# A change to a kernel

A Trainium2 kernel in Tile for eight cores. Each change is traced through the code before it is run; then its result is given, and at the end why.

## The inputs

From the reference program:

~~~python
kernel_name = 'mk_seq_preln_d1_jaxref_r8_11cc29'
~~~

The reference program's inputs, by name, type and shape, before any split over the cores:

~~~text
L0_attn_x: bfloat16 [4, 256, 512]
L0_attn_in_proj_w: bfloat16 [18560, 512]
L0_attn_conv_w: bfloat16 [10240, 1, 4]
L0_attn_conv_b: bfloat16 [10240]
L0_attn_dt_bias: bfloat16 [128]
L0_attn_A_log: bfloat16 [128]
L0_attn_D: bfloat16 [128]
L0_attn_norm_w: bfloat16 [8192]
L0_attn_out_proj_w: bfloat16 [512, 8192]
L0_ffn_w1: bfloat16 [1792, 512]
L0_ffn_w1_scale: bfloat16 [14, 4]
L0_ffn_w3: bfloat16 [1792, 512]
L0_ffn_w3_scale: bfloat16 [14, 4]
L0_ffn_w2: bfloat16 [512, 1792]
L0_ffn_w2_scale: bfloat16 [4, 14]
~~~

## The kernel

This version passes the check below.

~~~python
import numpy as np
import ml_dtypes
import concourse.bass as bass
import concourse.tile as tile
from concourse import mybir
BF = mybir.dt.bfloat16
F32 = mybir.dt.float32
ACT = mybir.ActivationFunctionType
ALU = mybir.AluOpType
ENG = mybir.EngineType
GROUPS = [list(range(8))]
def input_shard_spec():
    ab = ("core_a", "core_b")
    abh = ("core_a", "core_b", "hbm")
    return {
        "L0_attn_dt_bias": (abh,),
        "L0_attn_A_log": (abh,),
        "L0_attn_D": (abh,),
        "L0_attn_norm_w": (abh,),
        "L0_attn_out_proj_w": (None, abh),
        "L0_ffn_w1": ("hbm", ab),
        "L0_ffn_w1_scale": ("hbm", ab),
        "L0_ffn_w3": ("hbm", ab),
        "L0_ffn_w3_scale": ("hbm", ab),
        "L0_ffn_w2": (ab, "hbm"),
        "L0_ffn_w2_scale": (ab, "hbm"),
    }
def kernel(tc, ins, outs):
    from contextlib import ExitStack
    nc = tc.nc
    V, S, PE, G, SY = nc.vector, nc.scalar, nc.tensor, nc.gpsimd, nc.sync
    x = ins["L0_attn_x"].rearrange("b (z p) d -> p (b z) d", p=128)
    w_in = ins["L0_attn_in_proj_w"]
    out = outs[0]
    es = ExitStack()
    with es:
        cst = es.enter_context(tc.tile_pool(name="cst", bufs=1))
        wk = es.enter_context(tc.tile_pool(name="wk", bufs=2))
        dr = es.enter_context(tc.tile_pool(name="dr", bufs=1, space=bass.MemoryType.DRAM))
        ps = es.enter_context(tc.tile_pool(name="ps", bufs=1, space=bass.MemoryType.PSUM))
        es.enter_context(tc.manual_schedule(engines={ENG.Activation, ENG.PE, ENG.DVE, ENG.Pool}))
        cnt = {}
        def mm(shape, dt, name):
            return ps.tile(shape, dt, name=name, tag="mm", bufs=5)
        pid = nc.partition_id()
        idn = np.zeros((128, 192), dtype=np.float32)
        idn[:, 0:128] = np.eye(128)
        idn[0:64, 128:192] = np.eye(64)
        idn[64:128, 128:192] = np.eye(64)
        ident_d = nc.inline_tensor(idn.astype(ml_dtypes.bfloat16), name="ident_c")
        cm = np.zeros((128, 896), dtype=np.float32)
        cm[:, 0:128] = np.triu(np.ones((128, 128)))
        cm[0, 128:192] = 1
        cm[1, 192:256] = 1
        for r in range(8):
            for p in range(16):
                for t in range(6):
                    cm[16 * r + p, 256 + 96 * t + 16 * t + p] = 1
                for t in range(2):
                    cm[16 * r + p, 832 + 32 * t + 16 * t + p] = 1
        cm_d = nc.inline_tensor(cm.astype(ml_dtypes.bfloat16), name="cm_c")
        idf_d = nc.inline_tensor(np.eye(16, dtype=np.float32), name="idf_c")
        xa = cst.tile([128, 8, 512], BF, name="xa")
        SY.dma_start(out=xa[:, 0:2, :], in_=x[:, 0:2, :])
        idt = cst.tile([128, 192], BF, name="idt")
        G.dma_start(out=idt[:], in_=ident_d[:, :])
        ident, ident2 = idt[:, 0:128], idt[:, 128:192]
        wn = cst.tile([128, 18, 512], BF, name="wn")
        S.dma_start(out=wn[:, 0:2, :], in_=w_in[16384:18432].rearrange("(n g p) d -> g p n d", n=2, g=8)[bass.ds(pid, 1)].rearrange("g p n d -> (g p) n d"))
        wn_dt = cst.tile([16, 512], BF, name="wn_dt")
        S.dma_start(out=wn_dt[:], in_=w_in[bass.ds(pid * 16 + 18432, 16), :])
        SY.dma_start(out=xa[:, 2:4, :], in_=x[:, 2:4, :])
        cwr = cst.tile([64, 128, 4], BF, name="cwr")
        cwd = ins["L0_attn_conv_w"].rearrange("(n p) o k -> n p (o k)", p=128)
        cwh = ins["L0_attn_conv_w"].rearrange("(j a p) o k -> j a p (o k)", a=2, p=128)
        for a in range(2):
            S.dma_start(out=cwr[32 * a : 32 * a + 1], in_=cwd[bass.ds(pid + (64 + 8 * a), 1), :, :])
            S.dma_start(out=cwr[32 * a + 1 : 32 * a + 5], in_=cwh[bass.ds(pid * 4, 4), a])
        rows = cst.tile([20, 128], BF, name="rows")
        V.memset(rows[:], 0.0)
        cb = ins["L0_attn_conv_b"]
        G.dma_start(out=rows[8:10, :], in_=cb[8192:10240].rearrange("(a g q) -> g a q", a=2, g=8)[bass.ds(pid, 1)].rearrange("g a q -> (g a) q"))
        G.dma_start(out=rows[10:18, :], in_=cb.rearrange("(n p) -> n p", p=128)[bass.ds(pid * 8, 8), :])
        for i, nm in enumerate(("dt_bias", "A_log")):
            G.dma_start(out=rows[18 + i : 19 + i, 0:16], in_=ins[f"L0_attn_{nm}"].rearrange("(o h) -> o h", o=1))
        G.dma_start(out=rows[0:8, :], in_=ins["L0_attn_norm_w"].rearrange("(n p) -> n p", p=128))
        def ld_w(t0, n, base):
            SY.dma_start(out=wn[:, t0 : t0 + n, :], in_=w_in[bass.ds(pid * 1024 + base, 128 * n), :].rearrange("(n p) d -> p n d", p=128))
        ld_w(2, 2, 8192)
        ld_w(4, 2, 8192 + 256)
        ld_w(6, 2, 8192 + 512)
        ld_w(8, 2, 8192 + 768)
        ld_w(10, 4, 0)
        ld_w(14, 4, 512)
        cmt = cst.tile([128, 896], BF, name="cmt")
        SY.dma_start(out=cmt[:], in_=cm_d[:, :])
        SY.dma_start(out=xa[:, 4:8, :], in_=x[:, 4:8, :])
        d28 = cst.tile([2, 8], BF, name="d28")
        SY.dma_start(out=d28[:], in_=ins["L0_attn_D"].rearrange("(c h) -> h c", h=2))
        idf = cst.tile([16, 16], F32, name="idf")
        SY.dma_start(out=idf[:], in_=idf_d[:, :])
        nhalf = cst.tile([128, 1], F32, name="nhalf")
        G.memset(nhalf[:], -0.5)
        zer = cst.tile([128, 256], BF, name="zer")
        V.memset(zer[:], 1.0)
        ones = cst.tile([128, 1], BF, name="ones")
        G.memset(ones[:], 1.0)
        hps = [cst.tile([128, 2, 260], BF, name=f"hp{i}") for i in range(5)]
        for t in hps:
            G.memset(t[:, :, 0:4], 0.0)
        wdtT = cst.tile([128, 4, 16], BF, name="wdtT")
        def rsqrt_eps(dst, src, mul):
            n, p = dst.shape[1], dst.shape[0]
            tmp = wk.tile([128, 8], F32, name="rs_tmp", bufs=3)
            V.tensor_scalar(out=tmp[0:p, 0:n], in0=src, scalar1=mul, scalar2=1e-5, op0=ALU.mult, op1=ALU.add)
            G.tensor_tensor(out=dst, in0=tmp[0:p, 0:n], in1=nhalf[0:p, 0:1].to_broadcast([p, n]), op=ALU.pow)
        xnT, lnst = {}, {}
        def stat_z(b, z):
            if z == 0:
                lnst[b] = (wk.tile([128, 2, 2], F32, name="mv"), wk.tile([128, 2], F32, name="ln_rs"))
            mv, rs = lnst[b]
            st = wk.tile([128, 6], F32, name="bn_st")
            V.bn_stats(out=st[:], in_=xa[:, 2 * b + z, :])
            V.bn_aggr(out=mv[:, z, :], in_=st[:])
            if z == 1:
                rsqrt_eps(rs[:], mv[:, :, 1], 1.0)
        def ln_stat(b):
            stat_z(b, 0)
            stat_z(b, 1)
        xns = {}
        def ln_n(b):
            mv, rs = lnst[b]
            xns[b] = []
            for z in range(2):
                xn = wk.tile([128, 512], BF, name="xn")
                V.tensor_scalar(out=xn[:], in0=xa[:, 2 * b + z, :], scalar1=mv[:, z, 0:1], scalar2=rs[:, z : z + 1], op0=ALU.subtract, op1=ALU.mult)
                xns[b].append(xn)
        def ln_t(b):
            xT = wk.tile([128, 4, 256], BF, name="xT", bufs=3)
            pt = mm([128, 4, 256], BF, "ptx")
            for z in range(2):
                for k in range(4):
                    PE.transpose(pt[:, k, 128 * z : 128 * z + 128], xns[b][z][:, 128 * k : 128 * k + 128], ident)
            if b % 2:
                S.copy(out=xT[:], in_=pt[:])
            else:
                V.tensor_copy(out=xT[:], in_=pt[:])
            xnT[b] = xT
        WT = cst.tile([128, 4, 2304], BF, name="WT")
        def wtrans(e2, eng):
            pt = mm([128, 4, 256], BF, "ptw")
            for k in range(4):
                for e in range(2):
                    if e2 < 5:
                        o_ = pt[:, k, :].rearrange("p (e a q) -> p a e q", e=2, a=2)[:, e]
                    else:
                        o_ = pt[:, k, 128 * e : 128 * e + 128]
                    PE.transpose(o_, wn[:, 2 * e2 + e, 128 * k : 128 * k + 128], ident)
            if eng is S:
                S.copy(out=WT[:, :, 256 * e2 : 256 * e2 + 256], in_=pt[:])
            else:
                V.tensor_copy(out=WT[:, :, 256 * e2 : 256 * e2 + 256], in_=pt[:])
        warm = mm([128, 256], F32, "warm")
        for i in range(30):
            PE.matmul(warm[:], lhsT=zer[:, 0:128], rhs=zer[:], start=True, stop=True)
        stat_z(0, 0)
        stat_z(0, 1)
        stat_z(1, 0)
        ln_n(0)
        stat_z(1, 1)
        ln_t(0)
        wtrans(0, S)
        ptd = mm([128, 4, 16], BF, "ptd")
        for k in range(4):
            PE.transpose(ptd[:, k, :], wn_dt[:, 128 * k : 128 * k + 128], idt[0:16, 0:16])
        V.tensor_copy(out=wdtT[:], in_=ptd[:])
        wtrans(1, V)
        ptr = mm([128, 68], BF, "ptr")
        for k in range(4):
            for a in range(2):
                for e in range(2):
                    c0 = 20 + 12 * k + 6 * e
                    PE.transpose(ptr[64 * a : 64 * a + 64, c0 : c0 + 5], cwr[32 * a : 32 * a + 5, 64 * e : 64 * e + 64, k], idt[32 * a : 32 * a + 5, 32 * a : 32 * a + 5])
        PE.transpose(ptr[:, 0:20], rows[:], idt[0:20, 0:20])
        par = cst.tile([128, 68], F32, name="par")
        V.tensor_copy(out=par[:, 0:20], in_=ptr[:, 0:20])
        V.tensor_copy(out=par[:, 20:68].rearrange("p (n j) -> p n j", j=6)[:, :, 0:5], in_=ptr[:, 20:68].rearrange("p (n j) -> p n j", j=6)[:, :, 0:5])
        dgw = cst.tile([128, 10, 4, 64], BF, name="dgw")
        def mk_dgw(c):
            V.tensor_tensor(out=dgw[:, c], in0=ident2.unsqueeze(1).to_broadcast([128, 4, 64]),
                            in1=par[:, 20 + 6 * (c % 2) + c // 2 : 68 : 12].unsqueeze(2).to_broadcast([128, 4, 64]), op=ALU.mult)
        Acol = cst.tile([16, 1], F32, name="Acol")
        S.activation(Acol[:], par[0:16, 19:20], ACT.Exp)
        V.tensor_scalar(out=Acol[:], in0=Acol[:], scalar1=-1.0, scalar2=None, op0=ALU.mult)
        tri = cmt[:, 0:128]
        dtts, asums, Acs, ads, ALs = {}, {}, {}, {}, {}
        def dt_mm(b):
            pd = mm([16, 256], F32, "pd")
            for k in range(4):
                PE.matmul(pd[:], lhsT=wdtT[:, k, :], rhs=xnT[b][:, k, :], start=(k == 0), stop=(k == 3))
            dt_ = wk.tile([16, 256], F32, name="dt_", bufs=2)
            S.activation(dt_[:], pd[:], ACT.Softplus, bias=par[0:16, 18:19])
            Acs[b] = dt_
        def dt_a(b):
            dt_ = Acs[b]
            V.tensor_scalar(out=dt_[:], in0=dt_[:], scalar1=0.0, scalar2=100.0, op0=ALU.max, op1=ALU.min)
            dtb = wk.tile([16, 256], BF, name="dtb", bufs=2)
            V.tensor_copy(out=dtb[:], in_=dt_[:])
            V.tensor_scalar(out=dt_[:], in0=dt_[:], scalar1=Acol[:, 0:1], scalar2=None, op0=ALU.mult)
            Ac = wk.tile([16, 256], F32, name="Ac", bufs=2)
            V.tensor_tensor_scan(out=Ac[:], data0=zer[0:16, :], data1=dt_[:], initial=0.0, op0=ALU.mult, op1=ALU.add)
            ad = dr.tile([16, 256], F32, name=f"ad{b}")
            SY.dma_start(out=ad[:], in_=Ac[:])
            ads[b] = ad
            Acs[b] = (dtb, Ac)
        def dt_b(b):
            dtb, Ac = Acs[b]
            pdt = mm([128, 2, 16], BF, "pdt")
            pas = mm([128, 2, 16], F32, "pas")
            for tb in range(2):
                PE.transpose(pdt[:, tb, :], dtb[:, 128 * tb : 128 * tb + 128], idt[0:16, 0:16])
            for tb in range(2):
                PE.transpose(pas[:, tb, :], Ac[:, 128 * tb : 128 * tb + 128], idf[:])
            dtt = wk.tile([128, 2, 16], BF, name="dtt")
            V.tensor_copy(out=dtt[:], in_=pdt[:])
            dtts[b] = dtt
            asum = wk.tile([128, 2, 16], F32, name="asum")
            V.tensor_copy(out=asum[:], in_=pas[:])
            asums[b] = asum
        def al_dma(b):
            ALs[b] = []
            for q in range(2):
                al = cst.tile([128, 8, 256], F32, name=f"AL{q}_{b}", tag=f"AL{q}")
                SY.dma_start(out=al[:], in_=ads[b][8 * q : 8 * q + 8, :].partition_broadcast(128))
                ALs[b].append(al)
        hsTs, sgs, xchs = {}, {}, {}
        hpb = {}
        def proj(b, c0):
            pp = mm([128, 2, 256], F32, "pp")
            for i in range(2):
                c = c0 + i
                for k in range(4):
                    PE.matmul(pp[:, i, :], lhsT=WT[:, k, 128 * c : 128 * c + 128], rhs=xnT[b][:, k, :], start=(k == 0 and i == 0), stop=(k == 3), skip_group_check=True)
            return pp
        def a_proj(b, j):
            pp = proj(b, 2 * j)
            hp = hps[cnt.setdefault("hp", 0) % 5]
            cnt["hp"] += 1
            hpb[j] = hp
            if b == 0 and j % 2 == 0:
                V.tensor_copy(out=hp[:, :, 4:260], in_=pp[:])
            else:
                S.copy(out=hp[:, :, 4:260], in_=pp[:])
        def a_conv(b, js):
            hsT = hsTs[b]
            pcs = [ps.tile([128, 2, 256], F32, name=f"pc{a}", tag=f"pc{a}", bufs=1) for a in range(2)]
            for i, j in enumerate(js):
                for k in range(4):
                    for e in range(2):
                        for a in range(2):
                            PE.matmul(pcs[a][64 * e : 64 * e + 64, i, :], lhsT=dgw[64 * a : 64 * a + 64, 2 * j + e, k, :],
                                      rhs=hpb[j][64 * a : 64 * a + 64, e, 1 + k : 257 + k], start=(k == 0 and i == 0), stop=(k == 3), skip_group_check=True)
            for i, j in enumerate(js):
                for a in range(2):
                    c = 2 * j + a
                    S.activation(hsT[:, c, :], pcs[a][:, i, :], ACT.Silu, bias=par[:, 8 + c : 9 + c])
        def g_tile(b, j):
            pp = proj(b, 10 + 2 * j)
            S.activation(sgs[b][:, 2 * j : 2 * j + 2, :], pp[:], ACT.Silu)
        def xch_half(b, z):
            if z == 0:
                xchs[b] = wk.tile([128, 2, 16, 64], BF, name="xch", bufs=2)
            xch = xchs[b]
            pt = mm([128, 16, 64], BF, "ptx2")
            ptf = pt[:].rearrange("p h d -> p (h d)")
            for c in range(8):
                PE.transpose(ptf[:, 128 * c : 128 * c + 128], hsTs[b][:, 2 + c, 128 * z : 128 * z + 128], ident)
            V.tensor_tensor(out=xch[:, z], in0=pt[:], in1=dtts[b][:, z, :].unsqueeze(2).to_broadcast([128, 16, 64]), op=ALU.mult)
        def a_thunks(b):
            hsTs[b] = wk.tile([128, 10, 256], BF, name="hsT")
            sgs[b] = wk.tile([128, 8, 256], BF, name="sg")
            d = {f"P{j}": (lambda j=j: a_proj(b, j)) for j in range(5)}
            d.update(C01=lambda: a_conv(b, (0, 1)), C23=lambda: a_conv(b, (2, 3)), C4=lambda: a_conv(b, (4,)))
            d.update({f"G{j}": (lambda j=j: g_tile(b, j)) for j in range(4)})
            d.update({f"X{z}": (lambda z=z: xch_half(b, z)) for z in range(2)})
            return d
        def go(d, names):
            for n_ in names.split():
                d[n_]()
        A = {0: a_thunks(0)}
        a0 = A[0]
        mk_dgw(0)
        mk_dgw(1)
        dt_mm(0)
        go(a0, "P0")
        wtrans(2, S)
        mk_dgw(2)
        mk_dgw(3)
        go(a0, "P1")
        ln_n(1)
        dt_a(0)
        wtrans(3, V)
        go(a0, "P2")
        ln_t(1)
        go(a0, "C01")
        dt_b(0)
        al_dma(0)
        dt_mm(1)
        wtrans(4, S)
        mk_dgw(4)
        mk_dgw(5)
        go(a0, "P3")
        wtrans(5, V)
        mk_dgw(6)
        mk_dgw(7)
        go(a0, "P4")
        dt_a(1)
        go(a0, "C23")
        wtrans(6, S)
        mk_dgw(8)
        mk_dgw(9)
        go(a0, "G0")
        wtrans(7, V)
        go(a0, "G1 C4")
        wtrans(8, S)
        dt_b(1)
        go(a0, "G2 G3")
        won = cst.tile([128, 4, 1024], BF, name="won")
        SY.dma_start(out=won[:], in_=ins["L0_attn_out_proj_w"].rearrange("(n p) i -> p n i", p=128))
        w1a = cst.tile([128, 4, 128], BF, name="w1a")
        w1b = cst.tile([128, 3, 128], BF, name="w1b")
        w3n = cst.tile([128, 7, 128], BF, name="w3n")
        w2n = cst.tile([128, 7, 128], BF, name="w2n")
        w1v = ins["L0_ffn_w1"].rearrange("(n p) d -> p n d", p=128)
        SY.dma_start(out=w1a[:], in_=w1v[:, 0:4, :])
        SY.dma_start(out=w1b[:], in_=w1v[:, 4:7, :])
        SY.dma_start(out=w3n[:], in_=ins["L0_ffn_w3"].rearrange("(n p) d -> p n d", p=128))
        SY.dma_start(out=w2n[:], in_=ins["L0_ffn_w2"].rearrange("o (n f) -> o n f", n=7))
        scl = cst.tile([128, 3, 7], BF, name="scl")
        for i, nm in enumerate(("w1", "w3", "w2")):
            SY.dma_start(out=scl[:, i, :], in_=ins[f"L0_ffn_{nm}_scale"].rearrange("a b -> (a b)").partition_broadcast(128))
        NT, T0 = (6, 2), (0, 6)
        xo = [cst.tile([16 * NT[h], 512], BF, name=f"xo{h}") for h in range(2)]
        xr = ins["L0_attn_x"].rearrange("b (z r p) d -> (b z) r p d", z=2, r=8)
        for t in range(8):
            h, u = (0, t) if t < 6 else (1, t - 6)
            SY.dma_start(out=xo[h][16 * u : 16 * u + 16, :], in_=xr[t, bass.ds(pid, 1), :, :].rearrange("r p d -> (r p) d"))
        pdc = mm([128, 8], F32, "pdc")
        PE.matmul(pdc[:], lhsT=cmt[0:2, 128:256], rhs=d28[:], start=True, stop=True)
        dcol = cst.tile([128, 8], F32, name="dcol")
        V.tensor_copy(out=dcol[:], in_=pdc[:])
        dgD = cst.tile([128, 8, 128], BF, name="dgD")
        WoT = cst.tile([128, 8, 512], BF, name="WoT")
        F3 = cst.tile([128, 8, 896], BF, name="F3")
        F2X = cst.tile([128, 7168], BF, name="F2X", tag="wn")
        F2 = F2X[:, 0:7168].rearrange("p (r f) -> p r f", r=8)
        fl = lambda t: t[:].rearrange("p j f -> p (j f)")
        def prep_wo(c):
            pt = mm([128, 512], BF, "pto")
            for o in range(4):
                PE.transpose(pt[:, 128 * o : 128 * o + 128], won[:, o, 128 * c : 128 * c + 128], ident)
            if c >= 6:
                S.activation(WoT[:, c, :], pt[:], ACT.Copy, scale=par[:, c : c + 1])
            else:
                V.tensor_scalar(out=WoT[:, c, :], in0=pt[:], scalar1=par[:, c : c + 1], scalar2=None, op0=ALU.mult)
        def prep_dgd(c0, c1):
            for c in range(c0, c1):
                G.tensor_scalar(out=dgD[:, c, :], in0=ident, scalar1=dcol[:, c : c + 1], scalar2=None, op0=ALU.mult)
        def prep_t(i):
            pt = mm([128, 7, 128], BF, "ptf")
            srcs = ((w1a, 0, 4), (w1b, 4, 7)) if i == 0 else (((w3n, w2n)[i - 1], 0, 7),)
            for t, j0, j1 in srcs:
                for j in range(j0, j1):
                    PE.transpose(pt[:, j, :], t[:, j - j0, :], ident)
            for t, j0, j1 in srcs:
                V.tensor_tensor(out=t[:], in0=pt[:, j0:j1, :], in1=scl[:, i, j0:j1].unsqueeze(2).to_broadcast([128, j1 - j0, 128]), op=ALU.mult)
        F1 = []
        def gather(*pairs):
            with tc.collective(replica_groups=GROUPS, shared_outs=[p[0] for p in pairs], sems=1) as cc:
                (recv,) = cc.sems
                n = sum(cc.remote_dma_broadcast_einops(d_, fl(t), remote_sem=recv, repeat="R p f -> S p R f") for d_, t in pairs)
                cc.wait_inc(recv, n, acquire=[p[0] for p in pairs])
        def prep_f32():
            gather((F3[:], w3n), (F2, w2n))
        def prep_f1():
            F1.append(cst.tile([128, 8, 512], BF, name="F1a", tag="xa"))
            F1.append(cst.tile([128, 8, 384], BF, name="F1b", tag="won"))
            gather((F1[0][:], w1a), (F1[1][:], w1b))
        M0s, M1s = {}, {}
        def e_thunks(b):
            hsT = hsTs[b]
            d = {}
            cb0 = wk.tile([128, 256], BF, name="cb0")
            cb1 = wk.tile([128, 128], BF, name="cb1")
            M0 = [wk.tile([128, 8, 256], BF, name="M0", bufs=2) for _ in range(2)]
            M1 = [wk.tile([128, 8, 128], BF, name="M1", bufs=2) for _ in range(2)]
            M0s[b], M1s[b] = M0, M1
            asum = asums[b]
            Ds = {}
            def cb():
                pcb = mm([128, 384], F32, "pcb")
                PE.matmul(pcb[:, 0:256], lhsT=hsT[:, 0, 0:128], rhs=hsT[:, 1, :], start=True, stop=True, skip_group_check=True)
                PE.matmul(pcb[:, 256:384], lhsT=hsT[:, 0, 128:256], rhs=hsT[:, 1, 128:256], start=False, stop=True, skip_group_check=True)
                V.tensor_tensor(out=cb0[:, 0:128], in0=pcb[:, 0:128], in1=tri, op=ALU.mult)
                V.tensor_copy(out=cb0[:, 128:256], in_=pcb[:, 128:256])
                V.tensor_tensor(out=cb1[:], in0=pcb[:, 256:384], in1=tri, op=ALU.mult)
            def sub(u):
                if u > 5:
                    return
                q, i = divmod(u, 3)
                l0, sb = (0 if i == 0 else 128), (1 if i == 2 else 0)
                if u == 4 and b == 3:
                    dw = cst.tile([128, 2, 8, 128], F32, name="dw", tag="WT")
                    Ds[4], Ds[5] = dw[:, 0], dw[:, 1]
                elif not (u == 5 and b == 3):
                    Ds[u] = wk.tile([128, 8, 128], F32, name="Dt", bufs=4)
                D = Ds[u]
                G.tensor_tensor(out=D[:], in0=ALs[b][q][:, :, l0 : l0 + 128],
                                in1=asum[:, sb, 8 * q : 8 * q + 8].unsqueeze(2).to_broadcast([128, 8, 128]), op=ALU.subtract)
            def mul(o_, c_, w):
                V.tensor_tensor(out=o_, in0=o_, in1=c_.unsqueeze(1).to_broadcast([128, 8, w]), op=ALU.mult)
            def clamp(u):
                V.tensor_scalar(out=Ds[u][:], in0=Ds[u][:], scalar1=0.0, scalar2=None, op0=ALU.min)
            def e_(u):
                q, i = divmod(u, 3)
                o_ = (M0[q][:, :, 0:128], M0[q][:, :, 128:256], M1[q][:])[i]
                S.activation(o_, Ds[u][:], ACT.Exp)
                if b < 3:
                    sub(u + 4)
            d["CB"] = cb
            d.update({f"D{u}": (lambda u=u: sub(u)) for u in range(6)})
            d.update({f"K{u}": (lambda u=u: clamp(u)) for u in (0, 2, 3, 5)})
            for q in range(2):
                d[f"M0{q}"] = lambda q=q: mul(M0[q][:], cb0[:], 256)
                d[f"M1{q}"] = lambda q=q: mul(M1[q][:], cb1[:], 128)
            d.update({f"E{u}": (lambda u=u: e_(u)) for u in range(6)})
            return d
        yrs = {}
        def y_thunks(b):
            hsT, sg, xch = hsTs[b], sgs[b], xchs[b]
            M0, M1 = M0s[b], M1s[b]
            g = sg
            pss = ps.tile([128, 2], F32, name="pss", tag="pss", bufs=1)
            def ss_mm(cp, g2):
                for i in range(2):
                    c = 2 * cp + i
                    for tb in range(2):
                        PE.matmul(pss[:, tb : tb + 1], lhsT=g2[:, i, 128 * tb : 128 * tb + 128], rhs=ones[:], start=(c == 0 and tb == 0), stop=(c == 7), skip_group_check=True)
            g2s = {}
            def y_(cp):
                py = ps.tile([128, 2, 256], F32, name="py", tag=f"pc{cp % 2}", bufs=1)
                pe_d = b >= 2
                for i in range(2 if pe_d else 0):
                    c = 2 * cp + i
                    for hh in range(2):
                        PE.matmul(py[64 * hh : 64 * hh + 64, i, :], lhsT=dgD[:, c, 64 * hh : 64 * hh + 64], rhs=hsT[:, 2 + c, :], start=(i == 0), stop=False, skip_group_check=True)
                for i in range(2):
                    c = 2 * cp + i
                    for hh in range(2):
                        h = 2 * c + hh
                        PE.matmul(py[64 * hh : 64 * hh + 64, i, :], lhsT=xch[:, 0, h, :], rhs=M0[h // 8][:, h % 8, :], start=(not pe_d and i == 0), stop=False, skip_group_check=True)
                    for hh in range(2):
                        h = 2 * c + hh
                        PE.matmul(py[64 * hh : 64 * hh + 64, i, 128:256], lhsT=xch[:, 1, h, :], rhs=M1[h // 8][:, h % 8, :], start=False, stop=(i == 1), skip_group_check=True)
                gc = g[:, 2 * cp : 2 * cp + 2, :]
                if pe_d:
                    V.tensor_tensor(out=gc, in0=py[:], in1=sg[:, 2 * cp : 2 * cp + 2, :], op=ALU.mult)
                else:
                    yd = wk.tile([128, 2, 256], BF, name="yd", bufs=1)
                    for i in range(2):
                        c = 2 * cp + i
                        V.scalar_tensor_tensor(out=yd[:, i, :], in0=hsT[:, 2 + c, :], scalar=dcol[:, c : c + 1], in1=py[:, i, :], op0=ALU.mult, op1=ALU.add)
                    V.tensor_tensor(out=gc, in0=yd[:], in1=sg[:, 2 * cp : 2 * cp + 2, :], op=ALU.mult)
                g2 = wk.tile([128, 2, 256], BF, name="g2", bufs=2)
                V.tensor_tensor(out=g2[:], in0=gc, in1=gc, op=ALU.mult)
                g2s[cp] = g2
            ysend = wk.tile([128, 2, 512], BF, name="ysend", bufs=1)
            rstd = wk.tile([128, 2], F32, name="rstd")
            def s_(cp):
                ss_mm(cp, g2s[cp])
                if cp == 3:
                    rsqrt_eps(rstd[:], pss[:], 1.0 / 1024.0)
            def o_(tb):
                po = mm([128, 512], F32, "po")
                for c in range(8):
                    PE.matmul(po[:], lhsT=g[:, c, 128 * tb : 128 * tb + 128], rhs=WoT[:, c, :], start=(c == 0), stop=(c == 7))
                pos[tb] = po
            def v_(tb):
                V.tensor_scalar(out=ysend[:, tb, :], in0=pos[tb][:], scalar1=rstd[:, tb : tb + 1], scalar2=None, op0=ALU.mult)
            def send():
                yrt = cst.tile([128, 2, 512], BF, name=f"yr{b}")
                yr = yrt[:]
                with tc.collective(replica_groups=GROUPS, shared_outs=[yr], sems=1) as cc:
                    (recv,) = cc.sems
                    inc = cc.remote_dma_broadcast_einops(
                        yr.rearrange("q z f -> q (z f)").rearrange_multi_partition("(R p) f -> R p f", R=8),
                        ysend[:].rearrange("q z f -> q (z f)").rearrange_multi_partition("(S p) f -> S p f", S=8),
                        remote_sem=recv, rearrange="R S p f -> S R p f")
                    cc.wait_inc(recv, inc, acquire=[yr])
                yrs[b] = yr
            d = {f"Y{i}": (lambda i=i: y_(i)) for i in range(4)}
            d.update({f"S{i}": (lambda i=i: s_(i)) for i in range(4)})
            pos = {}
            d.update({f"O{i}": (lambda i=i: o_(i)) for i in range(2)})
            d.update({f"V{i}": (lambda i=i: v_(i)) for i in range(2)})
            d["SEND"] = send
            return d
        osl = out.rearrange("b (z r p) d -> (b z) p r d", z=2, r=8)
        def ffn_gen(part):
            nt = NT[part]
            T = 16 * nt
            px = mm([T, 512], F32, "px")
            PE.matmul(px[:], lhsT=idt[0:T, 0:T], rhs=xo[part][:], start=True, stop=False)
            for u in range(nt):
                t = T0[part] + u
                c0 = 256 + 96 * u if part == 0 else 832 + 32 * u
                PE.matmul(px[:], lhsT=cmt[:, c0 : c0 + T], rhs=yrs[t // 2][:, t % 2, :], start=False, stop=(u == nt - 1))
            st = wk.tile([128, 6], F32, name="bn_st")
            V.bn_stats(out=st[0:T], in_=px[:])
            mv = wk.tile([128, 2], F32, name="mv2")
            V.bn_aggr(out=mv[0:T], in_=st[0:T])
            rs = wk.tile([128, 2], F32, name="ln_rs")
            rsqrt_eps(rs[0:T, 0:1], mv[0:T, 1:2], 1.0)
            x2 = cst.tile([128, 512], F32, name="x2a", tag="AL1") if part == 0 else wk.tile([128, 512], F32, name="x2b", bufs=1)
            V.tensor_copy(out=x2[0:T], in_=px[:])
            yield
            xn = wk.tile([128, 512], BF, name="xn")
            V.tensor_scalar(out=xn[0:T], in0=x2[0:T], scalar1=mv[0:T, 0:1], scalar2=rs[0:T, 0:1], op0=ALU.subtract, op1=ALU.mult)
            yield
            ptx = mm([128, 4, T], BF, "ptx")
            for k in range(4):
                PE.transpose(ptx[:, k, :], xn[0:T, 128 * k : 128 * k + 128], idt[0:T, 0:T])
            x2T = wk.tile([128, 4, T], BF, name=f"x2T{part}", bufs=1)
            V.tensor_copy(out=x2T[:], in_=ptx[:])
            yield
            hT = wk.tile([128, 14, T], BF, name=f"hT{part}", tag=f"hT{part % 2}", bufs=1)
            for (a0, a1) in (((0, 5), (5, 10), (10, 14)), ((0, 7), (7, 14)))[part]:
                n = a1 - a0
                pg = mm([128, n, T], F32, "pg")
                pu = mm([128, n, T], F32, "pu")
                for p_ in (pg, pu):
                    for j in range(n):
                        fh, fj = divmod(a0 + j, 7)
                        for k in range(4):
                            if p_ is pu:
                                lw = F3[:, 2 * k + fh, 128 * fj : 128 * fj + 128]
                            elif fj < 4:
                                lw = F1[0][:, 2 * k + fh, 128 * fj : 128 * fj + 128]
                            else:
                                lw = F1[1][:, 2 * k + fh, 128 * (fj - 4) : 128 * (fj - 4) + 128]
                            PE.matmul(p_[:, j, :], lhsT=lw, rhs=x2T[:, k, :], start=(j == 0 and k == 0), stop=(k == 3), skip_group_check=True)
                sgl = wk.tile([128, 512], BF, name="sgl")
                sv = sgl[:, 0 : n * T].rearrange("p (n t) -> p n t", n=n)
                S.activation(sv, pg[:], ACT.Silu)
                V.tensor_tensor(out=hT[:, a0:a1, :], in0=pu[:], in1=sv, op=ALU.mult)
                yield
            om = cst.tile([T, 512], BF, name=f"om{part}", tag=("wn_dt", "cwr")[part % 2])
            pf = mm([128, 4, T], F32, "pf")
            for o in range(4):
                for fb in range(14):
                    PE.matmul(pf[:, o, :], lhsT=F2[:, 2 * o + fb // 7, 128 * (fb % 7) : 128 * (fb % 7) + 128], rhs=hT[:, fb, :], start=(o == 0 and fb == 0), stop=(fb == 13), skip_group_check=True)
            yT = wk.tile([128, 4, T], BF, name=f"yT{part}", bufs=1)
            V.tensor_copy(out=yT[:], in_=pf[:])
            yield
            pfo = mm([T, 512], F32, "pfo")
            for o in range(4):
                PE.matmul(pfo[:, 128 * o : 128 * o + 128], lhsT=yT[:, o, :], rhs=ident, start=(o == 0), stop=True, skip_group_check=True)
            V.tensor_tensor(out=om[:], in0=pfo[:], in1=x2[0:T], op=ALU.add)
            oall = cst.tile([T, 8, 512], BF, name=f"oall{part}", tag=("WT", "AL0")[part])
            with tc.collective(replica_groups=GROUPS, shared_outs=[oall[:]], sems=1) as cc:
                (recv,) = cc.sems
                inc = cc.remote_dma_broadcast_einops(oall[:], om[:], remote_sem=recv, repeat="R p f -> S p R f")
                cc.wait_inc(recv, inc, acquire=[oall[:]])
            for u in range(nt):
                SY.dma_start(out=osl[T0[part] + u], in_=oall[16 * u : 16 * u + 16, :, :])
            yield
        def seq(names, *ds):
            for n_ in names.split():
                for d in ds:
                    if n_ in d:
                        d[n_]()
                        break
                else:
                    raise KeyError(n_)
        wo = {f"W{c}": (lambda c=c: prep_wo(c)) for c in range(8)}
        wo.update({f"F{i}": (lambda i=i: prep_t(i)) for i in range(3)})
        E = {}
        A[1] = a_thunks(1)
        E[0] = e_thunks(0)
        misc = {"L2": lambda: ln_stat(2), "L3": lambda: ln_stat(3), "N2": lambda: ln_n(2), "N3": lambda: ln_n(3), "T2": lambda: ln_t(2), "T3": lambda: ln_t(3)}
        seq("D0 D1 D2 L2 D3 CB P0 K0 X0 E0 P1 X1 N2 E1 K2 P2 W0 E2 P3 K3 M00 T2 W1 E3 W2 K5 P4 E4 L3 M10 W3 E5", misc, {k_: a0[k_] for k_ in ("X0", "X1")}, E[0], A[1], wo)
        al_dma(1)
        E[1] = e_thunks(1)
        seq("C01 W4 G0 N3 CB W5 C23 D0 G1 D1 T3 D2", A[1], E[1], wo, misc)
        seq("M01 M11", E[0])
        seq("K0 G2 F1 C4 D3 F2 G3 X0 K2 X1 K3", A[1], E[1], wo, misc)
        prep_f32()
        dt_mm(2)
        dt_mm(3)
        ffn = [ffn_gen(p) for p in range(2)]
        def nx(p, n=1):
            for _ in range(n):
                next(ffn[p], None)
        for b in (1, 2):
            A[b + 1] = a_thunks(b + 1)
            ex = dict(wo)
            ex["AL"] = lambda: al_dma(b + 1)
            ex["DG0"] = lambda: prep_dgd(0, 4)
            ex["DG1"] = lambda: prep_dgd(4, 8)
            ex["A2"] = lambda: dt_a(2)
            seq("Y0 E0 P0 Y1 A2 E1 P1 AL DG0 Y2 S0 W6 E2 P2 M00 Y3 S1 W7 E3 P3 K5 M10 E4 P4 O0 S2 S3 V0 E5 O1 V1 SEND" if b == 1 else
                "Y0 E0 P0 Y1 E1 P1 AL DG1 Y2 S0 E2 P2 M00 Y3 S1 E3 P3 K5 M10 E4 P4 O0 S2 S3 V0 E5 O1 V1 SEND", A[b + 1], E[b], y_thunks(b - 1), ex)
            if b == 1:
                dt_a(3)
                dt_b(2)
            E[b + 1] = e_thunks(b + 1)
            go(A[b + 1], "C01")
            go(E[b], "M01 M11")
            if b == 1:
                seq("D0 D1 G0 CB C23 D2 D3 K0 F0 G1 C4 G2", A[2], E[2], wo)
                dt_b(3)
                seq("K2 G3 X0 K3 X1", A[2], E[2], wo)
                prep_f1()
            else:
                seq("D0 D1 G0 CB C23 D2 D3 K0 G1 C4 G2 K2 G3 D4 D5 X0 K3 X1", A[3], E[3])
        seq("E0 Y0 E1 Y1 E2 Y2 S0 E3 M00 Y3 S1 K5 E4 S2 O0 S3 M10 E5 V0 M01 O1 V1 SEND M11", E[3], y_thunks(2))
        Y3 = y_thunks(3)
        go(Y3, "Y0 Y1 Y2 S0 Y3 S1 S2")
        nx(0)
        go(Y3, "S3 O0 V0")
        nx(0)
        go(Y3, "O1 V1 SEND")
        nx(0, 3)
        nx(1)
        nx(0, 2)
        nx(1, 1)
        nx(0, 9)
        nx(1, 9)
~~~

## The check

Each version is built for the chip and then run in the instruction-level simulator with its race detector on. The run must end, and the outputs must be finite and agree with the reference within bounds. A version can fail by a data race, a semaphore race, a deadlock, NaN or inf, wrong values, a read of memory that it has not written, or a refusal by the build. The simulator fills memory that was never written with NaN and refuses most reads of bytes that still belong to an earlier tile. Tile gives a tile its slot at its first write; tiles of one tag take their slots in the order in which the code first writes them, while other ready work may be reordered; a deadlock over slots is found when the kernel is built.

## Change 1, to the kernel above

~~~diff
--- before.py
+++ after.py
@@ -392,11 +392,18 @@
             d = {}
             cb0 = wk.tile([128, 256], BF, name="cb0")
             cb1 = wk.tile([128, 128], BF, name="cb1")
-            M0 = [wk.tile([128, 8, 256], BF, name="M0", bufs=2) for _ in range(2)]
-            M1 = [wk.tile([128, 8, 128], BF, name="M1", bufs=2) for _ in range(2)]
+            if b == 3:
+                big = cst.tile([128, 4, 8, 256], BF, name="big", tag="WT")
+                M0 = [big[:, 2 + q] for q in range(2)]
+                M1 = [wk.tile([128, 8, 128], BF, name="M1l", tag="xT", bufs=3) for q in range(2)]
+            else:
+                M0 = [wk.tile([128, 8, 256], BF, name="M0", bufs=2) for _ in range(2)]
+                M1 = [wk.tile([128, 8, 128], BF, name="M1", bufs=2) for _ in range(2)]
             M0s[b], M1s[b] = M0, M1
             asum = asums[b]
             Ds = {}
+            if b == 3:
+                wide = big[:, 0:2].bitcast(F32)
             def cb():
                 pcb = mm([128, 384], F32, "pcb")
                 PE.matmul(pcb[:, 0:256], lhsT=hsT[:, 0, 0:128], rhs=hsT[:, 1, :], start=True, stop=True, skip_group_check=True)
@@ -409,10 +416,9 @@
                     return
                 q, i = divmod(u, 3)
                 l0, sb = (0 if i == 0 else 128), (1 if i == 2 else 0)
-                if u == 4 and b == 3:
-                    dw = cst.tile([128, 2, 8, 128], F32, name="dw", tag="WT")
-                    Ds[4], Ds[5] = dw[:, 0], dw[:, 1]
-                elif not (u == 5 and b == 3):
+                if u >= 4 and b == 3:
+                    Ds[u] = wide[:, u - 4]
+                else:
                     Ds[u] = wk.tile([128, 8, 128], F32, name="Dt", bufs=4)
                 D = Ds[u]
                 G.tensor_tensor(out=D[:], in0=ALs[b][q][:, :, l0 : l0 + 128],
@@ -480,12 +486,15 @@
                 ss_mm(cp, g2s[cp])
                 if cp == 3:
                     rsqrt_eps(rstd[:], pss[:], 1.0 / 1024.0)
-            def o_(tb):
-                po = mm([128, 512], F32, "po")
-                for c in range(8):
-                    PE.matmul(po[:], lhsT=g[:, c, 128 * tb : 128 * tb + 128], rhs=WoT[:, c, :], start=(c == 0), stop=(c == 7))
-                pos[tb] = po
+            def o_(tb, c0=0, c1=8):
+                if c0 == 0:
+                    pos[tb] = mm([128, 512], F32, "po")
+                for c in range(c0, c1):
+                    PE.matmul(pos[tb][:], lhsT=g[:, c, 128 * tb : 128 * tb + 128], rhs=WoT[:, c, :], start=(c == 0), stop=(c == 7))
             def v_(tb):
+                if b == 3 and tb:
+                    S.activation(ysend[:, tb, :], pos[tb][:], ACT.Copy, scale=rstd[:, tb : tb + 1])
+                    return
                 V.tensor_scalar(out=ysend[:, tb, :], in0=pos[tb][:], scalar1=rstd[:, tb : tb + 1], scalar2=None, op0=ALU.mult)
             def send():
                 yrt = cst.tile([128, 2, 512], BF, name=f"yr{b}")
@@ -502,6 +511,7 @@
             d.update({f"S{i}": (lambda i=i: s_(i)) for i in range(4)})
             pos = {}
             d.update({f"O{i}": (lambda i=i: o_(i)) for i in range(2)})
+            d.update({f"O{i}{z}": (lambda i=i, z=z: o_(i, 4 * z, 4 * z + 4)) for i in range(2) for z in range(2)})
             d.update({f"V{i}": (lambda i=i: v_(i)) for i in range(2)})
             d["SEND"] = send
             return d
@@ -557,8 +567,11 @@
             om = cst.tile([T, 512], BF, name=f"om{part}", tag=("wn_dt", "cwr")[part % 2])
             pf = mm([128, 4, T], F32, "pf")
             for o in range(4):
-                for fb in range(14):
-                    PE.matmul(pf[:, o, :], lhsT=F2[:, 2 * o + fb // 7, 128 * (fb % 7) : 128 * (fb % 7) + 128], rhs=hT[:, fb, :], start=(o == 0 and fb == 0), stop=(fb == 13), skip_group_check=True)
+                for fb in range(a0):
+                    PE.matmul(pf[:, o, :], lhsT=F2[:, 2 * o + fb // 7, 128 * (fb % 7) : 128 * (fb % 7) + 128], rhs=hT[:, fb, :], start=(o == 0 and fb == 0), stop=False, skip_group_check=True)
+            for o in range(4):
+                for fb in range(a0, 14):
+                    PE.matmul(pf[:, o, :], lhsT=F2[:, 2 * o + fb // 7, 128 * (fb % 7) : 128 * (fb % 7) + 128], rhs=hT[:, fb, :], start=False, stop=(fb == 13), skip_group_check=True)
             yT = wk.tile([128, 4, T], BF, name=f"yT{part}", bufs=1)
             V.tensor_copy(out=yT[:], in_=pf[:])
             yield
@@ -622,17 +635,20 @@
                 seq("K2 G3 X0 K3 X1", A[2], E[2], wo)
                 prep_f1()
             else:
-                seq("D0 D1 G0 CB C23 D2 D3 K0 G1 C4 G2 K2 G3 D4 D5 X0 K3 X1", A[3], E[3])
-        seq("E0 Y0 E1 Y1 E2 Y2 S0 E3 M00 Y3 S1 K5 E4 S2 O0 S3 M10 E5 V0 M01 O1 V1 SEND M11", E[3], y_thunks(2))
+                Y2 = y_thunks(2)
+                seq("D0 D1 G0 CB Y0 Y1 C23 D2 D3 K0 G1 C4 G2 K2 G3 D4 D5 X0 K3 Y2 X1 Y3", A[3], E[3], Y2)
+        go(E[3], "E0 E1 E2 E3 E4 K5 E5")
+        go(Y2, "S0 S1 S2 O0 S3")
+        go(E[3], "M00 M10")
+        go(Y2, "V0 O1")
         Y3 = y_thunks(3)
-        go(Y3, "Y0 Y1 Y2 S0 Y3 S1 S2")
+        go(Y3, "Y0 Y1")
+        go(Y2, "V1 SEND")
+        go(E[3], "M01 M11")
+        go(Y3, "O00 S0 O10 S1 Y2 Y3 S2 O01 S3 O11 V0 V1 SEND")
+        nx(0, 5)
+        nx(1)
         nx(0)
-        go(Y3, "S3 O0 V0")
-        nx(0)
-        go(Y3, "O1 V1 SEND")
-        nx(0, 3)
         nx(1)
-        nx(0, 2)
-        nx(1, 1)
         nx(0, 9)
         nx(1, 9)
~~~

### Trace

1. The diff, hunk by hunk.
- Hunk 1: for `b == 3`, `big` [128,4,8,256] BF takes tag "WT". `M0[q]` is `big[:, 2+q]`, `M1` moves to tag "xT" (bufs=3), and `wide` is `big[:, 0:2]` as F32.
- Hunk 2: `sub(4)` and `sub(5)` for b=3 write `wide[:, 0]` and `wide[:, 1]` instead of `dw`.
- Hunk 3: `o_` takes a column range. `v_(1)` for b=3 moves to ScalarE.
- Hunk 4: names O00, O01, O10, O11 are added.
- Hunk 5: the `pf` accumulation is split at `a0`.
- Hunk 6: Y(2) moves into the b==2 pass and the tail is reordered (tags pc0, pc1, g2, pss, mm).

2. Size of `big`. 4·8·256·2 = 16384 bytes per partition; `WT` is 4·2304·2 = 18432, so the slot does not grow. `M1l` is 8·128·2 = 2048 and `xT` is 4·256·2 = 2048. Space closes.

3. Do the views overlap? `big[:, 0:2]` covers bytes 0–8191, which as F32 is [128,2,8,128], so `wide[:, 0]` is bytes 0–4095 and `wide[:, 1]` 4096–8191. `M0[0]` is 8192–12287 and `M0[1]` 12288–16383. E4 reads `wide[:, 0]` and writes `M0[1][:, :, 128:256]`, which is disjoint. Offsets are multiples of 4, so fp32 alignment holds. The `bitcast` method itself does not occur in the earlier lines; its last dimension is contiguous here and halves cleanly.

4. Is WT overwritten while still read? `big` is created before C01 and the G tiles of A[3], but the slot is taken at the first write. That write is D4 on Pool: "... G2 K2 G3 D4 D5 ...". G3 is the last `proj` on WT, so D4 waits only on earlier work. E0 comes after D4. `oall0` is the third WT tile; its peers' writes come after all Y(3) matmuls in program order, through `shared_outs=[oall[:]]`. Closed.

5. Tag xT. Tiles in first-write order are xT0, xT1, xT2, xT3, M1l, M1l on 3 slots. xT3 follows xT0. The M1l writes are E2 and E5, after "G3" of A[3], so xT1, xT2 and xT3 have all had their last reads. No wait points forward.

6. g2 has bufs=2, while the new order runs Y0, Y1, Y2 and Y3 of batch 2 before S0. Does VectorE stall for ever? V at Y2 writes the third g2 and needs the first released by `ss_mm(0)`, a PE reader later in the code. PE's stream from there is Y2 matmuls, X1 transposes, Y3 matmuls, S0. Each must run without V passing Y2's g2 write.
- X1's PSUM tile: mm order is G0, pcb, G1, G2, G3, X0, X1 on 5 slots, so X0 and X1 need the slots of two earlier tiles, likely G0 and pcb. pcb is read in CB, earlier on V, and G0 by ScalarE's Silu.
- Y3's `py` is pc1. Its previous holder is C4's pc1, read by ScalarE's Silu. ScalarE passes C4, G2 and G3 without needing the blocked V.
- S0 reads the g2 of Y0, written long before, and writes `pss`, whose batch-1 reader is the earlier rsqrt.
So S0 runs, V finishes Y2, X1 and Y3's `gc`, then waits for S1, next on PE. S2 waits for Y2's g2, O0 for the `gc` writes, S3 for Y3's g2, all now reachable. The cycle does not form.

7. ScalarE in that window: E0–E4 read Ds[0..4] from Pool after K0, K2, K3 (on V before Y2); E5 needs K5, on V after Y3. V gets there by step 6, and nothing PE needs before S1 is behind E0. Closed.

8. pc0 and pc1 in the b==2 pass: C01, then Y0 (pc0), Y1 (pc1), then C23, C4, Y2 (pc0), Y3 (pc1). PE at Y0 waits for C01's Silu. C23 waits for V's `gc` of Y0 and Y1, which come after CB on V and need `sg` of batch 2, already made. One holder at a time.

9. Inputs of Y(2). `xchs[2]` comes from "X0 K3 X1" in the b==1 pass, and M0/M1 of batch 2 from `go(E[b], "M01 M11")` just before. dgD columns 0–3 come from DG0 and 4–7 from DG1 earlier in this pass. All written.

10. Y(3) split. `go(E[3], "M00 M10")` precedes Y0 and Y1. cp 0 uses heads 0–3 and cp 1 heads 4–7, so `h // 8` is 0 and only M0[0] and M1[0] are read. M01 and M11 come before Y2 and Y3 (heads 8–15). O00 and O10 read `g` columns 0–3, written by Y0 and Y1; O01 and O11 read 4–7 after Y2 and Y3.

11. Open accumulation groups. `pos[0]` and `pos[1]` stay open across S0, S1, Y2, Y3. Each is one mm bank (512 fp32 = 2 KiB); py has pc0/pc1 and pss its own: 5+2+1 = 8 banks. The Trainium skill's page on PSUM says a `first_mm` clears bits only in its own bank and quadrants, so the groups cannot disturb each other. c=0 alone starts and c=7 alone stops. mm after X1 holds O0, O1, O00, O10: four tiles, whose slots are freed by earlier reads.

12. ysend and rstd. ysend has bufs=1: Y(3)'s V0 follows Y(2)'s SEND. V0 (VectorE) and V1 (ScalarE, `ACT.Copy` with a per-partition `scale`) write disjoint halves and read different banks. PSUM read by ScalarE is legal, and `prep_wo` uses the same operand form. pss of Y(3) waits for Y(2)'s rsqrt read, which is earlier on V.

13. `pf` split: `a0` is local to the generator, ending at 10 for part 0 and 7 for part 1. First pass: o=0, fb=0 starts, clearing the bank; o=1..3 find clear bits and overwrite. Second pass: fb 10..13 (or 7..13) adds with `start=False`. Each o gets all 14 terms and stops at 13. Correct by the same rule.

14. Tail. Part 0 needs yrs[0..2] and runs after Y(3)'s SEND. `nx(0, 5)` yields through the second hT chunk. `nx(1)` needs yrs[3], already sent, so PE waits only on peers whose sends do not depend on the FFN. xn, ln_rs, bn_st and sgl rotate over two slots with earlier readers. The order of collectives (Y2, Y3, oall0, oall1) is the same on every core.

15. Forecast: no fault found. The riskiest new access is Y2's third g2 write ahead of S0; it closes because PE's path to `go(Y2, "S0 S1 S2 O0 S3")` needs nothing from V beyond that write. What remains is builder acceptance of `bitcast` on a sliced tile.

Verdict before the run: it passes the check (chance of passing: 84 in 100).

### Result

The version passed the check.

## Why change 1 passed

A near version produced NaN or inf:

~~~text
concourse.bass_interp.WorkerFailure: Worker process crashed during simulation: 1 (exit code 1), 2 (exit code 1), 3 (exit code 1), 4 (exit code 1), 7 (exit code 1), 8 (exit code 1)
Worker 1 raised bass_rust.NonfiniteError: dt.float32@big_1684_set+1024:[[4096, 128], [1, 1024]]_acted has 65024 nonfinite elements, 49.609375%
(The other workers' errors are in this exception's `raised`, and on stderr.)
~~~

From that version to this one:

~~~diff
--- before.py
+++ after.py
@@ -638,5 +638,5 @@
                 Y2 = y_thunks(2)
                 seq("D0 D1 G0 CB Y0 Y1 C23 D2 D3 K0 G1 C4 G2 K2 G3 D4 D5 X0 K3 Y2 X1 Y3", A[3], E[3], Y2)
-        go(E[3], "E0 E1 E2 E3 E4 E5 K5")
+        go(E[3], "E0 E1 E2 E3 E4 K5 E5")
         go(Y2, "S0 S1 S2 O0 S3")
         go(E[3], "M00 M10")
~~~

The easiest place to break is `go(E[3], "E0 E1 E2 E3 E4 K5 E5")`. `K5` clamps `Ds[5]` with `scalar1=0.0, scalar2=None, op0=ALU.min`, and `E5` then takes `ACT.Exp` of it into `M1[1]`. With "K5 E5", every exponent is at most 0, so the result is at most 1, and `cb1`, masked by `tri`, zeroes the positions where l is before s later. The near version ran "E5 K5", so Exp met raw differences.

The message fits that tile. An offset of 1024 fp32 elements in `big`, with 1024 elements per partition, is `wide[:, 1]`, which is `Ds[5]`. The row of 4096 fp32 is the 16384 bytes of `big`. The count 65024 is 8 × 8128, and 8128 is 128 × 127 / 2: for each of 8 heads, exactly the number of positions where time l is before source s, where a decreasing running sum makes the difference positive. Exp overflowed there; the mask comes too late to prevent it.

`E1` and `E4` need no clamp: with `l0 = 128` and `sb = 0`, l is never before s. The deciding rule, clamp before Exp and mask after, comes from the code; the message confirms it.

The trace in hindsight. No step misjudges the outcome, but two are inexact. Step 11 has `pos[1]` open across S0, while O10 opens it only after S0. Step 9 takes all of batch 2's M0 and M1 from "M01 M11", which multiply only the q = 1 halves; M00 and M10, earlier in the same pass, multiply the others. Step 7 touches the deciding order: "E5 needs K5, on V after Y3", but treats it as a question of progress only. It never says that the clamp keeps Exp finite, nor why units 1 and 4 may skip it. Steps 3, 6 and 13 close the other main risks: the byte ranges of `big`, the third `g2` write, and the split `pf` sum. The pass settles step 15's open doubt about `bitcast` on a sliced tile, as far as build and simulator go; the near message, with 4096 fp32 per row and offset 1024, agrees with step 3's layout. No chip run is shown.

To carry over. When a change reorders named stages around an exponential, check that each clamp still comes before the Exp that reads it, since a mask multiplied in afterwards cannot remove an overflow; check which blocks need no clamp from their index ranges.
